# A change to a kernel

A Trainium2 kernel in Tile for eight cores. Each change is traced through the code before it is run; then its result is given, and at the end why.

## The inputs

From the reference program:

~~~python
kernel_name = 'mk_adaln_d1_jaxref_r8_d2fa8e'
~~~

The reference program's inputs, by name, type and shape, before any split over the cores:

~~~text
L0_attn_x: bfloat16 [2, 512, 256]
L0_attn_w_qkv: bfloat16 [256, 768]
L0_attn_w_o: bfloat16 [256, 256]
L0_attn_dw1: bfloat16 [256, 1, 4, 128]
L0_attn_qkw: bfloat16 [1, 4, 128, 4, 16]
L0_attn_dd_w: bfloat16 [256, 1, 64]
L0_ffn_router_w: bfloat16 [256, 8]
L0_ffn_gate_w: bfloat16 [8, 256, 256]
L0_ffn_up_w: bfloat16 [8, 256, 256]
L0_ffn_down_w: bfloat16 [8, 256, 256]
L0_ffn_shared_gate_w: bfloat16 [256, 256]
L0_ffn_shared_up_w: bfloat16 [256, 256]
L0_ffn_shared_down_w: bfloat16 [256, 256]
L0_c: bfloat16 [2, 256]
L0_wmod: bfloat16 [256, 1536]
~~~

## The kernel

This version passes the check below.

~~~python
import numpy as np
from concourse import mybir, bass
from concourse.libnrt import PhysicalAddress, get_dma_mask_from_physical, logical_to_physical_core_id
F32 = mybir.dt.float32
F16 = mybir.dt.float16
BF = mybir.dt.bfloat16
U32 = mybir.dt.uint32
ACTF = mybir.ActivationFunctionType
ALU = mybir.AluOpType
AX = mybir.AxisListType
POOL = mybir.EngineType.Pool
NODE = 128
def input_shard_spec():
    return {"L0_attn_x": ("core_a", ("core_b", "hbm"), None), "L0_c": ("core_a", None)}
def peers(arm):
    base = (arm.logical - arm.logical % 8) % NODE
    return arm.logical % 8, [
        logical_to_physical_core_id(base + r, arm.node_id_4, trn_type="TRN2") for r in range(8)
    ]
def send(src_phys, dst_phys, mask, src, dst, sem):
    legal = get_dma_mask_from_physical(src_phys, dst_phys)
    mask &= legal
    pa = PhysicalAddress.from_phys(dst_phys)
    return bass.RemoteDMATransfer(
        dma_engine_mask=mask, srcs=[src], dsts=[bass.Dst(dst, rid=pa.rid, pnc=pa.pnc, write_sem=sem)]
    )
def bc(ap, axis, n):
    u = ap.unsqueeze(axis)
    shape = list(u.shape)
    shape[axis] = n
    return u.to_broadcast(shape)
def kernel(tc, ins, outs):
    nc = tc.nc
    with (
        tc.sbuf_pool(name="sb", bufs=1) as sb,
        tc.sbuf_pool(name="wk", bufs=2) as wk,
        tc.sbuf_pool(name="wk4", bufs=4) as wk4,
        tc.psum_pool(name="ps", bufs=1) as ps,
    ):
        got = [
            sb.tile([128, 4, 512], F16, name="rq"),
            sb.tile([128, 4, 128], F16, name="rA"),
            sb.tile([128, 4, 128], F16, name="rB"),
            sb.tile([128, 4, 256], F16, name="ro"),
            sb.tile([128, 8, 256], BF, name="fin"),
            sb.tile([128, 4, 256], F16, name="rv"),
        ]
        zz = sb.tile([128, 512], F16, name="zz")
        ones = sb.tile([128, 128], F32, name="ones")
        nc.gpsimd.memset(ones[:], 1.0)
        nc.vector.memset(got[4][:, 0:5, :], 0.0)
        nc.gpsimd.memset(got[4][:, 5:8, :], 0.0)
        nc.vector.memset(zz[:], 0.0)
        with tc.collective(replica_groups=[list(range(8))], shared_outs=[t[:] for t in got], sems=6) as cc:
            with tc.manual_schedule():
                body(tc, nc, cc, ins, outs, sb, wk, wk4, ps, got, zz, ones)
def body(tc, nc, cc, ins, outs, sb, wk, wk4, ps, got, zz, ones):
    pe, dve, act, pool, sp = nc.tensor, nc.vector, nc.scalar, nc.gpsimd, nc.sync
    rq, rA, rB, ro, fin, rv = got
    x, c = ins["L0_attn_x"], ins["L0_c"]
    psL = lambda: ps.tile([128, 512], F32, tag="L", bufs=3, name="psL")
    psU = lambda: ps.tile([128, 512], F32, tag="U", bufs=2, name="psU")
    psO = lambda: ps.tile([128, 512], F32, tag="O", bufs=2, name="psO")
    psM = lambda: ps.tile([128, 512], F32, tag="M", bufs=1, name="psM")
    xt = sb.tile([128, 256], BF, name="xt")
    cT = sb.tile([128, 2], BF, name="cT")
    wmod = sb.tile([128, 2, 1536], BF, name="wmod")
    dw1 = sb.tile([128, 2, 512], BF, name="dw1")
    wqkv = sb.tile([128, 2, 768], BF, name="wqkv")
    qkw = sb.tile([128, 4, 64], BF, name="qkw")
    ddw = sb.tile([128, 2, 64], BF, name="ddw")
    wo = sb.tile([128, 2, 256], BF, name="wo")
    rw = sb.tile([128, 2, 8], BF, name="rw")
    wmv = ins["L0_wmod"][:, :].rearrange("(k p) f -> p k f", p=128)
    sp.dma_start(out=xt[:], in_=x[0])
    with nc.allow_non_contiguous_dma(reason="tiny"):
        act.dma_start(out=cT[:], in_=c[0].rearrange("(k p) -> p k", p=128))
    sp.dma_start(out=wmod[:, :, 0:512], in_=wmv[:, :, 0:512])
    act.dma_start(out=dw1[:], in_=ins["L0_attn_dw1"][:, :, :, :].rearrange("(k p) g c f -> p k (g c f)", p=128))
    wqv = ins["L0_attn_w_qkv"][:, :].rearrange("(k p) f -> p k f", p=128)
    with nc.allow_non_contiguous_dma(reason="half rows"):
        sp.dma_start(out=wqkv[:, :, 512:768], in_=wqv[:, :, 512:768])
        sp.dma_start(out=wqkv[:, :, 0:512], in_=wqv[:, :, 0:512])
    with nc.allow_non_contiguous_dma(reason="small rows"):
        sp.dma_start(out=qkw[:], in_=ins["L0_attn_qkw"][0].rearrange("c k i n -> k c (i n)"))
        sp.dma_start(out=ddw[:], in_=ins["L0_attn_dd_w"][:, 0, :].rearrange("(k p) m -> p k m", p=128))
        sp.dma_start(out=rw[:], in_=ins["L0_ffn_router_w"][:, :].rearrange("(k p) f -> p k f", p=128))
    sp.dma_start(out=wo[:], in_=ins["L0_attn_w_o"][:, :].rearrange("(k p) f -> p k f", p=128))
    sp.dma_start(out=wmod[:, :, 512:1536], in_=wmv[:, :, 512:1536])
    def warm(n, cols=512):
        t = psM()
        for _ in range(n):
            pe.matmul(t[:, 0:cols], lhsT=zz[:, 0:128], rhs=zz[:, 0:cols], start=True, stop=True)
    warm(6)
    mhalf = sb.tile([128, 4], F32, name="mhalf")
    id32 = sb.tile([128, 128], F32, name="id32")
    idf = sb.tile([128, 128], F16, name="idf")
    idb = sb.tile([128, 128], BF, name="idb")
    cm = sb.tile([128, 512], BF, name="cm")
    iot = sb.tile([128, 8], U32, name="iot")
    onef = sb.tile([128, 128], F16, name="onef")
    scr = sb.tile([128, 1], F32, name="scr")
    Sel = sb.tile([128, 8, 128], F16, name="Sel")
    eps = sb.tile([128, 1], F32, name="eps")
    pool.memset(mhalf[:], -0.5)
    pool.memset(eps[:], 1e-5)
    sel = dict(pattern=[[-1, 128]], base=0, channel_multiplier=1)
    pool.affine_select(out=id32[:], in_=ones[:], compare_op=ALU.is_equal, fill=0.0, **sel)
    act.activation(scr[:], ones[:, 0:1], ACTF.Gelu_apprx_tanh)
    pool.memset(cm[:], 0.0)
    pool.affine_select(out=cm[:, 384:512], in_=cm[:, 384:512], compare_op=ALU.is_ge, fill=-1.0e30, **sel)
    pool.iota(iot[:], pattern=[[1, 8]], base=0, channel_multiplier=0, allow_small_or_imprecise_dtypes=True)
    pool.memset(onef[:], 1.0)
    sq = sb.tile([128, 4, 2, 17], F32, name="sq")
    pool.memset(sq[:, :, :, 16:17], 16e-6)
    dve.tensor_copy(idf[:], id32[:])
    dve.tensor_copy(idb[:], id32[:])
    dve.tensor_copy(Sel[:].rearrange("p a (h n) -> p a h n", n=16), bc(idf[:].rearrange("p (a n) -> p a n", n=16), 2, 8))
    def ln_stats(src, nm):
        st = sb.tile([128, 6], F32, name=nm + "st")
        mv = sb.tile([128, 2], F32, name=nm + "mv")
        rs = sb.tile([128, 1], F32, name=nm + "rs")
        dve.bn_stats(st[:], src)
        dve.bn_aggr(mv[:], st[:])
        dve.tensor_scalar(rs[:], mv[:, 1:2], 1e-5, None, ALU.add)
        pool.tensor_tensor(rs[:], rs[:], mhalf[:, 0:1], ALU.pow)
        return mv, rs
    mv1, rs1 = ln_stats(xt[:], "a")
    th = sb.tile([128, 2], F32, name="th")
    ch = sb.tile([128, 2], F32, name="ch")
    s32 = sb.tile([128, 2], F32, name="s32")
    r1 = sb.tile([128, 2], F32, name="r1")
    sp3 = sb.tile([128, 2, 3], BF, name="sp3")
    act.activation(th[:], cT[:], ACTF.Tanh, scale=0.5)
    dve.tensor_scalar(ch[:], cT[:], 0.5, None, ALU.mult)
    dve.scalar_tensor_tensor(s32[:], th[:], 1.0, ch[:], ALU.add, ALU.mult)
    dve.tensor_copy(sp3[:, :, 0], s32[:])
    xn = sb.tile([128, 256], F32, name="xn")
    dve.tensor_sub(sp3[:, :, 1], s32[:], sp3[:, :, 0])
    dve.tensor_scalar(xn[:], xt[:], mv1[:, 0:1], rs1[:], ALU.subtract, ALU.mult)
    dve.tensor_sub(r1[:], s32[:], sp3[:, :, 0])
    dve.tensor_sub(sp3[:, :, 2], r1[:], sp3[:, :, 1])
    modc = sb.tile([128, 12], F32, name="modc")
    pm = psU()
    for blk in range(4):
        for k in range(2):
            pe.matmul(pm[:, blk * 2 : blk * 2 + 2], lhsT=wmod[:, k, blk * 128 : blk * 128 + 128], rhs=sp3[:, k, 0:2],
                      start=k == 0, stop=k == 1)
    ptk = [psL(), psL()]
    for k in range(2):
        pe.transpose(ptk[k][:, 0:128], xn[:, k * 128 : (k + 1) * 128], id32[:])
    dve.tensor_reduce(modc[:, 0:4], pm[:, 0:8].rearrange("p (a b) -> p a b", b=2), AX.X, ALU.add)
    dve.tensor_scalar(modc[:, 2:4], modc[:, 2:4], 1.0, None, ALU.add)
    sa, ca, sb2, cb = modc[:, 0:2], modc[:, 2:4], modc[:, 6:8], modc[:, 8:10]
    hT = sb.tile([128, 2, 128], F16, name="hT")
    act.activation(hT[:, 0, :], ptk[0][:, 0:128], ACTF.Identity, bias=sa[:, 0:1], scale=ca[:, 0:1])
    dve.tensor_scalar(hT[:, 1, :], ptk[1][:, 0:128], ca[:, 1:2], sa[:, 1:2], ALU.mult, ALU.add)
    warm(2)
    def exchange(i, src, to=(0, 1, 2, 3)):
        for arm in tc.SwitchCoreId([POOL], n=4 * NODE):
            me, phys = peers(arm)
            gg, b = me % 4, me // 4
            cc.remote_dma_fused([
                send(phys[me], phys[b * 4 + j], 0xF << (4 * j), src(j), got[i][:, gg, :], cc.sems[i].sem)
                for j in to
            ])
    wqk = sb.tile([128, 2, 2, 256], BF, name="wqk")
    for a in range(2):
        for k in range(2):
            (pool if (a, k) == (1, 1) else dve).tensor_copy(wqk[:, k, a, :].rearrange("p (h n) -> p h n", n=16),
                                                           wqkv[:, k, a * 256 : a * 256 + 256].rearrange("p (n h) -> p h n", h=16))
    pv = psL()
    for k in range(2):
        pe.matmul(pv[:, 0:256], lhsT=hT[:, k, :], rhs=wqkv[:, k, 512:768].rearrange("p (n h) -> p h n", h=16),
                  start=k == 0, stop=k == 1)
    pay = sb.tile([128, 768], F16, name="pay")
    act.copy(pay[:, 512:768], pv[:, 0:256])
    exchange(5, lambda j: pay[:, 512:768])
    dwh = sb.tile([128, 4, 128], F16, name="dwh")
    for a in range(2):
        pt = psL()
        for ci in range(2):
            c0 = (2 * a + ci) * 128
            for k in range(2):
                pe.matmul(pt[:, ci * 128 : (ci + 1) * 128], lhsT=dw1[:, k, c0 : c0 + 128], rhs=hT[:, k, :],
                          start=k == 0, stop=k == 1)
        act.activation(dwh[:, 2 * a : 2 * a + 2, :].rearrange("p a t -> p (a t)"), pt[:, 0:256], ACTF.Gelu_apprx_tanh)
    wd = [psU(), psU()]
    pqk = [psL(), psL()]
    def proj(which):
        for j in range(2):
            for k in range(2):
                pe.matmul(pqk[which][:, j * 128 : (j + 1) * 128], lhsT=wqk[:, k, which, 128 * j : 128 * j + 128],
                          rhs=hT[:, k, :], start=k == 0, stop=k == 1)
    def dyn(a):
        for ci in (2 * a, 2 * a + 1):
            pe.matmul(wd[a][:, ci % 2 * 64 : ci % 2 * 64 + 64], lhsT=dwh[:, ci, :], rhs=qkw[:, ci, :],
                      start=True, stop=True)
    proj(0)
    dyn(0)
    proj(1)
    dyn(1)
    pdd = psO()
    for k in range(2):
        pe.matmul(pdd[:, 0:64], lhsT=hT[:, k, :], rhs=ddw[:, k, :], start=k == 0, stop=k == 1)
    warm(12)
    dd = sb.tile([128, 2, 2, 16], F32, name="dd")
    act.activation(pay[:, 0:256], pqk[0][:, 0:256], ACTF.Copy, scale=0.25)
    act.copy(pay[:, 256:512], pqk[1][:, 0:256])
    act.activation(dd[:].rearrange("p a b m -> p (a b m)"), pdd[:, 0:64], ACTF.Tanh)
    W = [w[:, 0:128].rearrange("p (c i n) -> p c i n", i=4, n=16) for w in wd]
    Am = sb.tile([128, 4, 2, 2, 64], F16, name="Am")
    ss = sb.tile([128, 4, 2], F32, name="ss")
    rr = sb.tile([128, 4, 2], F32, name="rr")
    w1 = sb.tile([128, 4, 2, 16], F32, name="w1")
    w2 = sb.tile([128, 4, 2, 16], F32, name="w2")
    pr = [[sb.tile([128, 2, 16, 16], F32, name=f"pr{a}{i}") for i in range(2)] for a in range(2)]
    tt = [sb.tile([128, 2, 256], F32, name=f"tt{a}") for a in range(2)]
    def rms(a):
        cs = slice(2 * a, 2 * a + 2)
        dve.tensor_copy(w1[:, cs], W[a][:, :, 0:2, :])
        dve.tensor_mul(sq[:, cs, :, 0:16], w1[:, cs], w1[:, cs])
        dve.tensor_reduce(ss[:, cs], sq[:, cs], AX.X, ALU.add)
        dve.tensor_scalar(w2[:, cs], W[a][:, :, 2:4, :], 4.0, None, ALU.mult)
    def rpow(a, i):
        cs = slice(2 * a, 2 * a + 2)
        pool.tensor_tensor(rr[:, cs, i], ss[:, cs, i], mhalf[:, 0:2], ALU.pow)
    def outer(a, i):
        cs = slice(2 * a, 2 * a + 2)
        u1, u2 = w1[:, cs, i, :], w2[:, cs, i, :]
        o_, i_ = (u2, u1) if a == 0 else (u1, u2)
        dve.tensor_mul(pr[a][i][:], bc(o_, 3, 16), bc(i_, 2, 16))
    def mix1(a):
        for ci in range(2):
            act.activation(tt[a][:, ci, :], pr[a][1][:, ci].rearrange("p m n -> p (m n)"), ACTF.Copy,
                           scale=rr[:, 2 * a + ci, 1:2])
            dg = tt[a][:, ci, 0:256:17]
            pool.tensor_add(dg, dg, dd[:, a, ci])
    def mix0(a):
        for ci in range(2):
            dve.scalar_tensor_tensor(Am[:, :, a, ci, :], pr[a][0][:, ci].rearrange("p (g m) n -> p g (m n)", g=4),
                                     rr[:, 2 * a + ci, 0:1], tt[a][:, ci, :].rearrange("p (g f) -> p g f", g=4),
                                     ALU.mult, ALU.add)
    rms(0)
    rpow(0, 1)
    exchange(0, lambda j: pay[:, 0:512])
    rpow(0, 0)
    outer(0, 1)
    dve.tensor_scalar(dd[:, :, 0, :], dd[:, :, 0, :], 1.0, None, ALU.add)
    outer(0, 0)
    mix1(0)
    act.activation(scr[:], ones[:, 0:1], ACTF.Exp)
    rms(1)
    rpow(1, 1)
    mix0(0)
    outer(1, 1)
    AT = sb.tile([128, 4, 128], F16, name="AT")
    pa = [psL(), psL()]
    for j in range(4):
        pe.matmul(pa[j // 2][:, j % 2 * 128 : j % 2 * 128 + 128], lhsT=Am[:, j, 0].rearrange("p c f -> p (c f)"),
                  rhs=idf[:], start=True, stop=True)
    pm = psO()
    for blk in range(4, 12):
        for k in range(2):
            pe.matmul(pm[:, blk * 3 : blk * 3 + 3], lhsT=wmod[:, k, blk * 128 : blk * 128 + 128],
                      rhs=sp3[:, k, :], start=k == 0, stop=k == 1)
    warm(5)
    act.copy(AT[:, 0:2].rearrange("p j t -> p (j t)"), pa[0][:, 0:256])
    dve.tensor_copy(AT[:, 2:4].rearrange("p j t -> p (j t)"), pa[1][:, 0:256])
    exchange(1, lambda j: AT[:, j, :])
    rpow(1, 0)
    outer(1, 0)
    mix1(1)
    mix0(1)
    dve.tensor_reduce(modc[:, 4:12], pm[:, 12:36].rearrange("p (a b) -> p a b", b=3), AX.X, ALU.add)
    dve.tensor_scalar(modc[:, 8:10], modc[:, 8:10], 1.0, None, ALU.add)
    exchange(2, lambda j: Am[:, j, 1].rearrange("p c f -> p (c f)"))
    cc.wait_inc(cc.sems[5], 16, acquire=[rv[:]])
    cc.wait_inc(cc.sems[0], 16, acquire=[rq[:]])
    cc.wait_inc(cc.sems[1], 16, acquire=[rA[:]])
    qT = lambda r, j: rq[:, r, j * 128 : (j + 1) * 128]
    kT = lambda r, j: rq[:, r, 256 + j * 128 : 384 + j * 128]
    kT_ = lambda n, j: rq[:, 0:n, 256 + j * 128 : 384 + j * 128]
    vv = lambda r: rv[:, r, :]
    kx = sb.tile([128, 2, 4, 512], F16, name="kx")
    qx = [sb.tile([128, 2, 4, 128], F16, name=f"qx{r}") for r in range(4)]
    vx = [sb.tile([128, 4, 256], F16, name=f"vx{r}") for r in range(4)]
    op = sb.tile([128, 4, 256], F16, name="op")
    ats = {}
    def selp(r, ci, ps_=psM, on_dve=False):
        pa = ps_()
        for m in range(4):
            pe.matmul(pa[:, m * 128 : (m + 1) * 128], lhsT=Sel[:, ci * 4 + m, :], rhs=rA[:, r, :],
                      start=True, stop=True)
        at = wk4.tile([128, 4, 128], F16, name="at")
        (dve.tensor_copy if on_dve else act.copy)(at[:].rearrange("p m t -> p (m t)"), pa[:])
        ats[r, ci] = at
    def mult(r, ci, eng1=dve):
        src, dst = ((qT, qx[r][:, :, :, :]), (kT, kx[:, :, :, r * 128 : (r + 1) * 128]))[ci]
        for j in range(2):
            (eng1 if j else dve).tensor_mul(dst[:, j], bc(src(r, j), 1, 4), ats[r, ci][:])
    def buildv(r, n, eng):
        eng.tensor_mul(
            vx[r][:, n, :].rearrange("p (h m) -> p h m", m=16),
            vv(r).rearrange("p (h m) -> p h m", m=16), bc(rB[:, r, 64 + n * 16 : 80 + n * 16], 1, 16))
    def selh(r, ci, h, ps_, on_dve=False):
        pa = ps_()
        for m in range(2):
            pe.matmul(pa[:, m * 128 : (m + 1) * 128], lhsT=Sel[:, ci * 4 + 2 * h + m, :], rhs=rA[:, r, :],
                      start=True, stop=True)
        at = sb.tile([128, 2, 128], F16, tag="ah", bufs=8, name="ah")
        (dve.tensor_copy if on_dve else act.copy)(at[:].rearrange("p m t -> p (m t)"), pa[:, 0:256])
        ats[r, ci, h] = at
    def multh(r, ci, h, split=False):
        hs = slice(2 * h, 2 * h + 2)
        dst = (qx[r][:, :, hs, :], kx[:, :, hs, r * 128 : (r + 1) * 128])[ci]
        src = rq[:, r, ci * 256 : ci * 256 + 256].rearrange("p (j t) -> p j t", j=2)
        at = ats[r, ci, h]
        for eng, js in ((dve, slice(0, 1)), (pool, slice(1, 2))) if split else ((dve, slice(0, 2)),):
            n = js.stop - js.start
            eng.tensor_mul(dst[:, js], bc(src[:, js], 2, 2), bc(at[:], 1, n))
    class Item:
        pass
    plan = [(0, (0, 1), 0), (1, (0, 1), 1), (1, (2, 3), 1)] + [(2, (n,), 2) for n in range(4)]
    plan += [(3, (n,), 3) for n in range(4)] + [(0, (2, 3), 4)]
    part0 = sb.tile([128, 256], F16, name="part0")
    items = []
    for i, (r, hs_, g) in enumerate(plan):
        t = Item()
        t.r, t.hs, t.g, t.na = r, hs_, g, len(hs_)
        t.ext, t.nb, t.w = (r + 1) * 128, r + 1, (r + 1) * 128 * len(hs_)
        t.first = i == 0 or plan[i - 1][2] != g
        t.last = i == len(plan) - 1 or plan[i + 1][2] != g
        items.append(t)
    def logits(t, parts=(0, 1)):
        if 0 in parts:
            t.pl = psL()
        for a, n in enumerate(t.hs):
            c0 = a * t.ext
            for j in range(2) if 0 in parts else ():
                pe.matmul(t.pl[:, c0 : c0 + t.ext], lhsT=qx[t.r][:, j, n, :], rhs=kT_(t.nb, j), start=j == 0, stop=False)
            for j in range(2) if 1 in parts else ():
                pe.matmul(t.pl[:, c0 : c0 + t.ext], lhsT=qT(t.r, j), rhs=kx[:, j, n, 0 : t.ext], start=False, stop=j == 1)
        t.ng = wk4.tile([128, 2], F32, name="ng")
        t.su = wk4.tile([128, 2], F32, name="su")
        t.P = wk4.tile([128, 512], F16, name="P")
    def rowmax(t):
        t.ml = wk4.tile([128, 512], F32, name="ml")
        for a in range(t.na):
            cs = slice(a * t.ext, (a + 1) * t.ext)
            dve.tensor_tensor_reduce(t.ml[:, cs], t.pl[:, cs], cm[:, 512 - t.ext : 512], -1.0, 3.0e38, ALU.add, ALU.min,
                                     t.ng[:, a : a + 1])
    def expo(t):
        for a in range(t.na):
            cs = slice(a * t.ext, (a + 1) * t.ext)
            act.activation(t.P[:, cs], t.ml[:, cs], ACTF.Exp, bias=t.ng[:, a : a + 1], scale=-1.0,
                           accum_out=t.su[:, a : a + 1])
    def diag(t):
        ri = wk4.tile([128, 2], F32, name="ri")
        dve.reciprocal(ri[:, 0 : t.na], t.su[:, 0 : t.na])
        t.dg = wk4.tile([128, 2, 128], F16, name="dg")
        pool.affine_select(out=t.dg[:, 0 : t.na, :], in_=bc(ri[:, 0 : t.na], 2, 128), compare_op=ALU.is_equal,
                           fill=0.0, pattern=[[0, t.na], [-1, 128]], base=0, channel_multiplier=1)
    def transp(t):
        pp = psM()
        for a in range(t.na):
            for b in range(t.nb):
                bs = slice(a * t.ext + b * 128, a * t.ext + (b + 1) * 128)
                pe.matmul(pp[:, bs], lhsT=t.P[:, bs], rhs=t.dg[:, a, :], start=True, stop=True)
        t.PT = wk4.tile([128, 512], F16, name="PT")
        act.copy(t.PT[:, 0 : t.w], pp[:, 0 : t.w])
    def pv_(t):
        t.pu = psU()
        t.o = psO()[:, 0:256] if t.first else items[items.index(t) - 1].o
        if t.g == 4:
            pe.matmul(t.o, lhsT=idf[:], rhs=part0[:], start=True, stop=False)
        mm = []
        for a, n in enumerate(t.hs):
            for b in range(t.nb):
                bs = slice(a * t.ext + b * 128, a * t.ext + (b + 1) * 128)
                mm.append((0, t.pu[:, a * 256 : a * 256 + 256], t.PT[:, bs], vv(b), b == 0, b == t.nb - 1))
                for j in range(2):
                    js = slice(j * 128, (j + 1) * 128)
                    mm.append((1, t.o[:, js], vx[b][:, n, js], t.PT[:, bs],
                               t.first and a == 0 and b == 0 and j == 0 and t.g != 4, False))
        if t.g == 4:
            mm.sort(key=lambda m: m[0])
        for _, o_, l_, r_, st_, sp_ in mm:
            pe.matmul(o_, lhsT=l_, rhs=r_, start=st_, stop=sp_)
    def zmul(t):
        t.Z = wk4.tile([128, 2, 256], F16, name="Z")
        n0 = t.hs[0]
        for h in ((slice(0, 1), slice(1, 2)) if t.g == 4 else (slice(0, t.na),)):
            n = h.stop - h.start
            dve.tensor_mul(
                t.Z[:, h, :].rearrange("p a (h m) -> p a h m", m=16),
                t.pu[:, h.start * 256 : h.stop * 256].rearrange("p (a h m) -> p a h m", a=n, m=16),
                bc(rB[:, t.r, (n0 + h.start) * 16 : (n0 + h.stop) * 16].rearrange("p (a m) -> p a m", m=16), 2, 16))
        t.zs = [t.Z[:, a, :] for a in range(t.na)]
        if not t.first:
            t.zs = items[items.index(t) - 1].zs + t.zs
        while t.g != 4 and not (t.g == 3 and t.last) and len(t.zs) > 1:
            zs = wk4.tile([128, 256], F16, name="zs")
            dve.tensor_add(zs[:], t.zs[0], t.zs[1])
            t.zs = [zs[:]] + t.zs[2:]
    def zadd(t):
        if not t.last:
            return
        for i, z in enumerate(t.zs):
            for j in range(2):
                js = slice(j * 128, (j + 1) * 128)
                pe.matmul(t.o[:, js], lhsT=z[:, js], rhs=idf[:], start=False, stop=i == len(t.zs) - 1 and j == 1)
        act.copy(part0[:] if t.g == 0 else op[:, t.r, :], t.o)
    gate = sb.tile([128, 2, 2], F32, name="gate")
    gt = sb.tile([128, 2, 2], F32, name="gt")
    wor = sb.tile([128, 2, 256], F16, name="wor")
    woT = sb.tile([128, 2, 256], F16, name="woT")
    gab = sb.tile([128, 256], F32, name="gab")
    rgab = sb.tile([128, 256], F32, name="rgab")
    dgb = sb.tile([128, 2, 128], F16, name="dgb")
    dgr = sb.tile([128, 2, 128], F16, name="dgr")
    rgb = sb.tile([128, 2], F32, name="rgb")
    ga, gb = gate[:, 0, :], gate[:, 1, :]
    def side1():
        raw = modc[:].rearrange("p (a b) -> p a b", a=2)[:, :, 4:6]
        pool.tensor_scalar(gt[:], raw, 0.0, 0.5, ALU.is_ge, ALU.mult)
        pool.tensor_scalar(gate[:], raw, 0.25, None, ALU.max)
        pool.tensor_tensor(gt[:], gt[:], gate[:], ALU.add)
        pool.tensor_scalar(gate[:], raw, -0.25, -0.25, ALU.min, ALU.add)
        pool.tensor_tensor(gate[:], gt[:], gate[:], ALU.add)
    def side2():
        dve.reciprocal(rgb[:], gb)
        for k in range(2):
            act.activation(wor[:, k, :].rearrange("p (h n) -> p h n", n=16),
                           wo[:, k, :].rearrange("p (n h) -> p h n", h=16), ACTF.Copy, scale=ga[:, k : k + 1])
            pool.affine_select(out=dgb[:, k, :], in_=gb[:, k : k + 1].to_broadcast([128, 128]),
                               compare_op=ALU.is_equal, fill=0.0, **sel)
            pool.affine_select(out=dgr[:, k, :], in_=rgb[:, k : k + 1].to_broadcast([128, 128]),
                               compare_op=ALU.is_equal, fill=0.0, **sel)
    def side3():
        pw = psL()
        for j in range(2):
            for k in range(2):
                pe.matmul(pw[:, j * 256 + k * 128 : j * 256 + (k + 1) * 128], lhsT=wor[:, k, 128 * j : 128 * j + 128],
                          rhs=idf[:], start=True, stop=True)
        act.copy(woT[:].rearrange("p a b -> p (a b)"), pw[:])
    def side4():
        pg = psL()
        for k in range(2):
            pe.matmul(pg[:, k * 128 : (k + 1) * 128], lhsT=onef[:], rhs=dgb[:, k, :], start=True, stop=True)
        act.copy(gab[:], pg[:, 0:256])
        pr_ = psL()
        for k in range(2):
            pe.matmul(pr_[:, k * 128 : (k + 1) * 128], lhsT=onef[:], rhs=dgr[:, k, :], start=True, stop=True)
        act.copy(rgab[:], pr_[:, 0:256])
    def front(t):
        logits(t)
        rowmax(t)
        expo(t)
    vq = [(0, 0), (0, 1), (1, 0), (1, 1), (1, 2), (1, 3), (0, 2), (0, 3)] + [(r, n) for r in (2, 3) for n in range(4)]
    def vchunk(k):
        for _ in range(k):
            if vq:
                r, n = vq.pop(0)
                buildv(r, n, pool)
    I = items
    N = len(items)
    selh(0, 0, 0, psU)
    selh(0, 1, 0, psO, on_dve=True)
    selh(1, 0, 0, psU)
    selh(1, 1, 0, psO)
    selh(0, 1, 1, psM)
    selh(1, 0, 1, psL)
    selh(1, 1, 1, psL)
    selp(2, 0, psU)
    multh(0, 0, 0)
    multh(0, 1, 0, True)
    logits(I[0])
    multh(1, 0, 0)
    multh(1, 1, 0, True)
    multh(0, 1, 1)
    rowmax(I[0])
    expo(I[0])
    logits(I[1])
    cc.wait_inc(cc.sems[2], 16, acquire=[rB[:]])
    multh(1, 0, 1)
    vchunk(2)
    selp(2, 1, psO)
    multh(1, 1, 1)
    diag(I[0])
    rowmax(I[1])
    logits(I[2])
    expo(I[1])
    transp(I[0])
    mult(2, 0)
    logits(I[3], (0,))
    pv_(I[0])
    vchunk(2)
    rowmax(I[2])
    diag(I[1])
    expo(I[2])
    transp(I[1])
    mult(2, 1)
    logits(I[3], (1,))
    selp(3, 0, psL)
    zmul(I[0])
    vchunk(2)
    diag(I[2])
    rowmax(I[3])
    expo(I[3])
    extra = {
        1: [lambda: selp(3, 1)],
        2: [lambda: mult(3, 0)],
        3: [side1, lambda: mult(3, 1)],
        6: [lambda: selh(0, 0, 1, psM)],
        7: [lambda: multh(0, 0, 1), side2],
        10: [lambda: exchange(3, lambda j: op[:, j, :], (1, 2))],
    }
    wgu = sb.tile([128, 9, 2, 2, 256], BF, name="wgu")
    wdn = sb.tile([128, 9, 2, 256], BF, name="wdn")
    pool.tensor_copy(wgu[0:1, :, :, :, 0], rA[0:1, 0, 0:36].rearrange("p (a b c) -> p a b c", a=9, b=2))
    pool.tensor_copy(wdn[0:1, :, :, 0], rA[0:1, 0, 0:18].rearrange("p (a b) -> p a b", a=9))
    for j, nm in enumerate(("gate", "up")):
        for k in range(2):
            sp.dma_start(
                out=wgu[:, 0:8, k, j, :],
                in_=ins[f"L0_ffn_{nm}_w"][:, k * 128 : (k + 1) * 128, :].rearrange("e p f -> p e f"),
            )
        sp.dma_start(
            out=wgu[:, 8, :, j, :], in_=ins[f"L0_ffn_shared_{nm}_w"][:, :].rearrange("(k p) f -> p k f", p=128)
        )
    for k in range(2):
        sp.dma_start(
            out=wdn[:, 0:8, k, :],
            in_=ins["L0_ffn_down_w"][:, k * 128 : (k + 1) * 128, :].rearrange("e p f -> p e f"),
        )
    sp.dma_start(out=wdn[:, 8, :, :], in_=ins["L0_ffn_shared_down_w"][:, :].rearrange("(k p) f -> p k f", p=128))
    for i in range(1, N):
        t = I[i]
        if i + 2 < N:
            diag(I[i + 2])
        vchunk(2)
        if i >= 2:
            zmul(I[i - 1])
        if i + 3 < N:
            logits(I[i + 3])
            rowmax(I[i + 3])
        if i + 1 < N:
            transp(I[i + 1])
        if i + 3 < N:
            expo(I[i + 3])
        pv_(t)
        zadd(I[i - 1])
        for f in extra.get(i, []):
            f()
    zmul(items[-1])
    zadd(items[-1])
    exchange(3, lambda j: op[:, j, :], (0, 3))
    cc.wait_inc(cc.sems[3], 16, acquire=[ro[:]])
    side3()
    side4()
    act.activation(scr[:], ones[:, 0:1], ACTF.Sqrt)
    py = psU()
    pe.matmul(py[:, 0:256], lhsT=idb[:], rhs=xt[:], start=True, stop=False)
    warm(5)
    for s_ in range(4):
        for j in range(2):
            pe.matmul(py[:, 0:256], lhsT=ro[:, s_, j * 128 : (j + 1) * 128], rhs=woT[:, j, :], start=False,
                      stop=s_ == 3 and j == 1)
    warm(5)
    x2 = sb.tile([128, 256], F32, name="x2")
    x2g = sb.tile([128, 256], F16, name="x2g")
    xc = sb.tile([128, 256], F16, name="xc")
    st2 = sb.tile([128, 6], F32, name="st2")
    mv2 = sb.tile([128, 2], F32, name="mv2")
    rs2 = sb.tile([128, 1], F32, name="rs2")
    drs = sb.tile([128, 128], F16, name="drs")
    dve.bn_stats(st2[:], py[:, 0:256])
    dve.bn_aggr(mv2[:], st2[:])
    act.activation(rs2[:], mv2[:, 1:2], ACTF.Sqrt, bias=eps[:], scale=1.0)
    dve.tensor_scalar(xc[:], py[:, 0:256], mv2[:, 0:1], None, ALU.subtract)
    dve.reciprocal(rs2[:], rs2[:])
    dve.tensor_scalar(drs[:], idf[:], rs2[:], None, ALU.mult)
    act.copy(x2[:], py[:, 0:256])
    pool.tensor_mul(x2g[:], x2[:], rgab[:])
    h2T = sb.tile([128, 2, 128], F16, name="h2T")
    ptk = [psL(), psL()]
    for k in range(2):
        pe.matmul(ptk[k][:, 0:128], lhsT=xc[:, k * 128 : (k + 1) * 128], rhs=drs[:], start=True, stop=True)
    act.activation(h2T[:, 0, :], ptk[0][:, 0:128], ACTF.Identity, bias=sb2[:, 0:1], scale=cb[:, 0:1])
    act.activation(scr[:], ones[:, 0:1], ACTF.Tanh)
    dve.tensor_scalar(h2T[:, 1, :], ptk[1][:, 0:128], cb[:, 1:2], sb2[:, 1:2], ALU.mult, ALU.add)
    warm(2)
    plg = psL()
    for k in range(2):
        pe.matmul(plg[:, 0:8], lhsT=h2T[:, k, :], rhs=rw[:, k, :], start=k == 0, stop=k == 1)
    psh = psO()
    for j in range(2):
        for h in range(2):
            for k in range(2):
                pe.matmul(psh[:, (2 * j + h) * 128 : (2 * j + h + 1) * 128], lhsT=wgu[:, 8, k, j, h * 128 : (h + 1) * 128],
                          rhs=h2T[:, k, :], start=j == h == k == 0, stop=j == h == k == 1)
    pf = psO()
    pe.matmul(pf[:, 0:256], lhsT=idf[:], rhs=x2g[:], start=True, stop=False)
    mx = sb.tile([128, 8], F32, name="mx")
    ix = sb.tile([128, 8], U32, name="ix")
    oh = sb.tile([128, 8], F16, name="oh")
    sc = sb.tile([128, 1], F32, name="sc")
    sg = sb.tile([128, 1], F16, name="sg")
    dve.max(mx[:], plg[:, 0:8])
    act.activation(sc[:], mx[:, 0:1], ACTF.Tanh, scale=0.5)
    dve.max_index(ix[:], mx[:], plg[:, 0:8])
    dve.tensor_tensor(oh[:], iot[:], ix[:, 0:1].to_broadcast([128, 8]), ALU.is_equal)
    mb = sb.tile([128, 8, 128], F16, name="mb")
    hxe = sb.tile([128, 8, 2, 128], F16, name="hxe")
    pmk = [psL(), psL(), psM(), psL()]
    for q in range(4):
        for e in range(2):
            pe.matmul(pmk[q][:, e * 128 : (e + 1) * 128],
                      lhsT=oh[:, 2 * q + e : 2 * q + e + 1].to_broadcast([128, 128]), rhs=idf[:], start=True, stop=True)
    tsh = sb.tile([128, 256], F32, name="tsh")
    shT = sb.tile([128, 2, 128], F16, name="shT")
    sgb = sb.tile([128, 128], F32, name="sgb")
    sg2 = sb.tile([128, 128], F32, name="sg2")
    flat = lambda t: t[:].rearrange("p a b -> p (a b)")
    for k in range(2):
        dve.tensor_mul(hxe[:, 0:2, k, :], bc(h2T[:, k, :], 1, 2), pmk[0][:, 0:256].rearrange("p (e t) -> p e t", e=2))
    dve.tensor_scalar(sg[:], sc[:], 0.5, 0.5, ALU.mult, ALU.add)
    for q in (1, 2, 3, 0):
        es = slice(2 * q, 2 * q + 2)
        act.copy(mb[:, es, :].rearrange("p e t -> p (e t)"), pmk[q][:, 0:256])
        for k in range(2) if q else ():
            dve.tensor_mul(hxe[:, es, k, :], bc(h2T[:, k, :], 1, 2), mb[:, es, :])
    act.activation(tsh[:], psh[:, 0:256], ACTF.Tanh, scale=0.5)
    dve.scalar_tensor_tensor(tsh[:], tsh[:], 1.0, psh[:, 0:256], ALU.add, ALU.mult)
    dve.scalar_tensor_tensor(flat(shT), tsh[:], 0.5, psh[:, 256:512], ALU.mult, ALU.mult)
    def ffn_in(pt, j, hs, qs):
        for q in qs:
            for k in range(2):
                for e in (2 * q, 2 * q + 1):
                    for h in hs:
                        pe.matmul(pt[h][:, h * 128 : h * 128 + 128], lhsT=wgu[:, e, k, j, h * 128 : (h + 1) * 128],
                                  rhs=hxe[:, e, k, :], start=e == 0 and k == 0 and (h == 0 or pt[0] is not pt[1]),
                                  stop=e == 7 and k == 1 and h == hs[-1])
    gsc = sb.tile([128, 2, 128], F32, name="gsc")
    gs2 = sb.tile([128, 2, 128], F32, name="gs2")
    tse = sb.tile([128, 2, 128], F32, name="tse")
    hse = sb.tile([128, 2, 128], F16, name="hse")
    hxd = sb.tile([128, 2, 8, 128], F16, name="hxd")
    pgt = psU()
    ffn_in([pgt, pgt], 0, (0, 1), (0, 1))
    pss = psM()
    pe.matmul(pss[:, 0:128], lhsT=sg[:, 0:1].to_broadcast([128, 128]), rhs=idf[:], start=True, stop=True)
    act.copy(sgb[:], pss[:, 0:128])
    act.activation(sg2[:], pss[:, 0:128], ACTF.Square, scale=0.5**0.5)
    ffn_in([pgt, pgt], 0, (0, 1), (2, 3))
    for h in range(2):
        hs = slice(h * 128, (h + 1) * 128)
        dve.tensor_mul(gsc[:, h, :], pgt[:, hs], sgb[:])
        act.activation(tse[:, h, :], gsc[:, h, :], ACTF.Tanh, scale=0.5)
        dve.tensor_mul(gs2[:, h, :], pgt[:, hs], sg2[:])
    pup = [psU(), psL()]
    ffn_in(pup, 1, (0,), range(4))
    for k in range(2):
        pe.matmul(pf[:, 0:256], lhsT=shT[:, k, :], rhs=wdn[:, 8, k, :], start=False, stop=False)
    ffn_in(pup, 1, (1,), range(4))
    for h in range(2):
        dve.scalar_tensor_tensor(gs2[:, h, :], tse[:, h, :], 1.0, gs2[:, h, :], ALU.add, ALU.mult)
    for h in range(2):
        hs = slice(h * 128, (h + 1) * 128)
        dve.tensor_mul(hse[:, h, :], gs2[:, h, :], pup[h][:, hs])
        for es in (slice(0, 4), slice(4, 8)):
            dve.tensor_mul(hxd[:, h, es, :], bc(hse[:, h, :], 1, 4), mb[:, es, :])
    for k in range(2):
        for e in range(8):
            pe.matmul(pf[:, 0:256], lhsT=hxd[:, k, e, :], rhs=wdn[:, e, k, :], start=False, stop=e == 7 and k == 1)
    y = sb.tile([128, 256], BF, name="y")
    dve.tensor_mul(y[:], pf[:, 0:256], gab[:])
    for arm in tc.SwitchCoreId([POOL], n=4 * NODE):
        me, phys = peers(arm)
        cc.remote_dma_fused([send(phys[me], phys[0], 0xFFFF, y[:], fin[:, me, :], cc.sems[4].sem)])
        if me == 0:
            cc.wait_inc(cc.sems[4], 96, acquire=[fin[:]])
    sp.dma_start(out=outs[0][:, :, :].flatten_outer_dims().rearrange("(r p) d -> p r d", p=128), in_=fin[:])
~~~

## The check

Each version is built for the chip and then run in the instruction-level simulator with its race detector on. The run must end, and the outputs must be finite and agree with the reference within bounds. A version can fail by a data race, a semaphore race, a deadlock, NaN or inf, wrong values, a read of memory that it has not written, or a refusal by the build. The simulator fills memory that was never written with NaN and refuses most reads of bytes that still belong to an earlier tile. Tile gives a tile its slot at its first write; tiles of one tag take their slots in the order in which the code first writes them, while other ready work may be reordered; a deadlock over slots is found when the kernel is built.

## Change 1, to the kernel above

~~~diff
--- before.py
+++ after.py
@@ -38,12 +38,11 @@
         tc.psum_pool(name="ps", bufs=1) as ps,
     ):
         got = [
-            sb.tile([128, 4, 512], F16, name="rq"),
+            sb.tile([128, 4, 768], F16, name="rq"),
             sb.tile([128, 4, 128], F16, name="rA"),
             sb.tile([128, 4, 128], F16, name="rB"),
             sb.tile([128, 4, 256], F16, name="ro"),
             sb.tile([128, 8, 256], BF, name="fin"),
-            sb.tile([128, 4, 256], F16, name="rv"),
         ]
         zz = sb.tile([128, 512], F16, name="zz")
         ones = sb.tile([128, 128], F32, name="ones")
@@ -51,12 +50,12 @@
         nc.vector.memset(got[4][:, 0:5, :], 0.0)
         nc.gpsimd.memset(got[4][:, 5:8, :], 0.0)
         nc.vector.memset(zz[:], 0.0)
-        with tc.collective(replica_groups=[list(range(8))], shared_outs=[t[:] for t in got], sems=6) as cc:
+        with tc.collective(replica_groups=[list(range(8))], shared_outs=[t[:] for t in got], sems=5) as cc:
             with tc.manual_schedule():
                 body(tc, nc, cc, ins, outs, sb, wk, wk4, ps, got, zz, ones)
 def body(tc, nc, cc, ins, outs, sb, wk, wk4, ps, got, zz, ones):
     pe, dve, act, pool, sp = nc.tensor, nc.vector, nc.scalar, nc.gpsimd, nc.sync
-    rq, rA, rB, ro, fin, rv = got
+    rq, rA, rB, ro, fin = got
     x, c = ins["L0_attn_x"], ins["L0_c"]
     psL = lambda: ps.tile([128, 512], F32, tag="L", bufs=3, name="psL")
     psU = lambda: ps.tile([128, 512], F32, tag="U", bufs=2, name="psU")
@@ -76,12 +75,11 @@
     with nc.allow_non_contiguous_dma(reason="tiny"):
         act.dma_start(out=cT[:], in_=c[0].rearrange("(k p) -> p k", p=128))
     sp.dma_start(out=wmod[:, :, 0:512], in_=wmv[:, :, 0:512])
-    act.dma_start(out=dw1[:], in_=ins["L0_attn_dw1"][:, :, :, :].rearrange("(k p) g c f -> p k (g c f)", p=128))
     wqv = ins["L0_attn_w_qkv"][:, :].rearrange("(k p) f -> p k f", p=128)
-    with nc.allow_non_contiguous_dma(reason="half rows"):
+    act.dma_start(out=wqkv[:, :, 0:512], in_=wqv[:, :, 0:512])
+    sp.dma_start(out=dw1[:], in_=ins["L0_attn_dw1"][:, :, :, :].rearrange("(k p) g c f -> p k (g c f)", p=128))
+    with nc.allow_non_contiguous_dma(reason="small rows"):
         sp.dma_start(out=wqkv[:, :, 512:768], in_=wqv[:, :, 512:768])
-        sp.dma_start(out=wqkv[:, :, 0:512], in_=wqv[:, :, 0:512])
-    with nc.allow_non_contiguous_dma(reason="small rows"):
         sp.dma_start(out=qkw[:], in_=ins["L0_attn_qkw"][0].rearrange("c k i n -> k c (i n)"))
         sp.dma_start(out=ddw[:], in_=ins["L0_attn_dd_w"][:, 0, :].rearrange("(k p) m -> p k m", p=128))
         sp.dma_start(out=rw[:], in_=ins["L0_ffn_router_w"][:, :].rearrange("(k p) f -> p k f", p=128))
@@ -113,6 +111,8 @@
     pool.memset(onef[:], 1.0)
     sq = sb.tile([128, 4, 2, 17], F32, name="sq")
     pool.memset(sq[:, :, :, 16:17], 16e-6)
+    ddm = sb.tile([128, 4, 2, 64], F16, name="ddm")
+    pool.memset(ddm[:], 0.0)
     dve.tensor_copy(idf[:], id32[:])
     dve.tensor_copy(idb[:], id32[:])
     dve.tensor_copy(Sel[:].rearrange("p a (h n) -> p a h n", n=16), bc(idf[:].rearrange("p (a n) -> p a n", n=16), 2, 8))
@@ -152,10 +152,69 @@
     dve.tensor_reduce(modc[:, 0:4], pm[:, 0:8].rearrange("p (a b) -> p a b", b=2), AX.X, ALU.add)
     dve.tensor_scalar(modc[:, 2:4], modc[:, 2:4], 1.0, None, ALU.add)
     sa, ca, sb2, cb = modc[:, 0:2], modc[:, 2:4], modc[:, 6:8], modc[:, 8:10]
+    wqk = sb.tile([128, 2, 2, 256], BF, name="wqk")
+    def reorder(eng, a, k):
+        eng.tensor_copy(wqk[:, k, a, :].rearrange("p (h n) -> p h n", n=16),
+                        wqkv[:, k, a * 256 : a * 256 + 256].rearrange("p (n h) -> p h n", h=16))
+    reorder(pool, 0, 1)
+    reorder(dve, 0, 0)
     hT = sb.tile([128, 2, 128], F16, name="hT")
     act.activation(hT[:, 0, :], ptk[0][:, 0:128], ACTF.Identity, bias=sa[:, 0:1], scale=ca[:, 0:1])
     dve.tensor_scalar(hT[:, 1, :], ptk[1][:, 0:128], ca[:, 1:2], sa[:, 1:2], ALU.mult, ALU.add)
+    reorder(pool, 1, 1)
+    reorder(dve, 1, 0)
     warm(2)
+    dwh = sb.tile([128, 4, 128], F16, name="dwh")
+    wd = [psU(), psU()]
+    pqk = [psO(), psO()]
+    def proj(which):
+        for j in range(2):
+            for k in range(2):
+                pe.matmul(pqk[which][:, j * 128 : (j + 1) * 128], lhsT=wqk[:, k, which, 128 * j : 128 * j + 128],
+                          rhs=hT[:, k, :], start=k == 0, stop=k == 1)
+    def hidden(a, pt):
+        for ci in range(2):
+            c0 = (2 * a + ci) * 128
+            for k in range(2):
+                pe.matmul(pt[:, ci * 128 : (ci + 1) * 128], lhsT=dw1[:, k, c0 : c0 + 128], rhs=hT[:, k, :],
+                          start=k == 0, stop=k == 1)
+    def dyn(a):
+        for ci in (2 * a, 2 * a + 1):
+            pe.matmul(wd[a][:, ci % 2 * 64 : ci % 2 * 64 + 64], lhsT=dwh[:, ci, :], rhs=qkw[:, ci, :],
+                      start=True, stop=True)
+    pv, ph0, ph1 = psL(), psL(), psL()
+    proj(0)
+    hidden(0, ph0)
+    proj(1)
+    for k in range(2):
+        pe.matmul(pv[:, 0:256], lhsT=hT[:, k, :], rhs=wqkv[:, k, 512:768].rearrange("p (n h) -> p h n", h=16),
+                  start=k == 0, stop=k == 1)
+    hidden(1, ph1)
+    dyn(0)
+    pdd = psM()
+    for k in range(2):
+        pe.matmul(pdd[:, 0:64], lhsT=hT[:, k, :], rhs=ddw[:, k, :], start=k == 0, stop=k == 1)
+    dyn(1)
+    w1 = sb.tile([128, 4, 2, 16], F32, name="w1")
+    w2 = sb.tile([128, 4, 2, 16], F32, name="w2")
+    W = [w[:, 0:128].rearrange("p (c i n) -> p c i n", i=4, n=16) for w in wd]
+    dd = sb.tile([128, 2, 2, 16], F32, name="dd")
+    pay = sb.tile([128, 768], F16, name="pay")
+    dve.tensor_scalar(pay[:, 0:256], pqk[0][:, 0:256], 0.25, None, ALU.mult)
+    act.activation(dwh[:, 0:2, :].rearrange("p a t -> p (a t)"), ph0[:, 0:256], ACTF.Gelu_apprx_tanh)
+    dve.tensor_copy(pay[:, 256:512], pqk[1][:, 0:256])
+    act.copy(pay[:, 512:768], pv[:, 0:256])
+    act.activation(w2[:, 0:2], W[0][:, :, 2:4, :], ACTF.Copy, scale=4.0)
+    act.activation(dwh[:, 2:4, :].rearrange("p a t -> p (a t)"), ph1[:, 0:256], ACTF.Gelu_apprx_tanh)
+    act.activation(dd[:].rearrange("p a b m -> p (a b m)"), pdd[:, 0:64], ACTF.Tanh)
+    act.activation(dd[:, :, 0, :], dd[:, :, 0, :], ACTF.Copy, bias=1.0)
+    act.activation(w2[:, 2:4], W[1][:, :, 2:4, :], ACTF.Copy, scale=4.0)
+    warm(12)
+    d0 = ddm[:].rearrange("p j c f -> p (j c f)")
+    for ci in range(2):
+        for j in range(4):
+            o0 = j * 128 + ci * 64 + 4 * j
+            pool.tensor_copy(d0[:, o0 : o0 + 52 : 17], dd[:, 0, ci, 4 * j : 4 * j + 4])
     def exchange(i, src, to=(0, 1, 2, 3)):
         for arm in tc.SwitchCoreId([POOL], n=4 * NODE):
             me, phys = peers(arm)
@@ -164,56 +223,9 @@
                 send(phys[me], phys[b * 4 + j], 0xF << (4 * j), src(j), got[i][:, gg, :], cc.sems[i].sem)
                 for j in to
             ])
-    wqk = sb.tile([128, 2, 2, 256], BF, name="wqk")
-    for a in range(2):
-        for k in range(2):
-            (pool if (a, k) == (1, 1) else dve).tensor_copy(wqk[:, k, a, :].rearrange("p (h n) -> p h n", n=16),
-                                                           wqkv[:, k, a * 256 : a * 256 + 256].rearrange("p (n h) -> p h n", h=16))
-    pv = psL()
-    for k in range(2):
-        pe.matmul(pv[:, 0:256], lhsT=hT[:, k, :], rhs=wqkv[:, k, 512:768].rearrange("p (n h) -> p h n", h=16),
-                  start=k == 0, stop=k == 1)
-    pay = sb.tile([128, 768], F16, name="pay")
-    act.copy(pay[:, 512:768], pv[:, 0:256])
-    exchange(5, lambda j: pay[:, 512:768])
-    dwh = sb.tile([128, 4, 128], F16, name="dwh")
-    for a in range(2):
-        pt = psL()
-        for ci in range(2):
-            c0 = (2 * a + ci) * 128
-            for k in range(2):
-                pe.matmul(pt[:, ci * 128 : (ci + 1) * 128], lhsT=dw1[:, k, c0 : c0 + 128], rhs=hT[:, k, :],
-                          start=k == 0, stop=k == 1)
-        act.activation(dwh[:, 2 * a : 2 * a + 2, :].rearrange("p a t -> p (a t)"), pt[:, 0:256], ACTF.Gelu_apprx_tanh)
-    wd = [psU(), psU()]
-    pqk = [psL(), psL()]
-    def proj(which):
-        for j in range(2):
-            for k in range(2):
-                pe.matmul(pqk[which][:, j * 128 : (j + 1) * 128], lhsT=wqk[:, k, which, 128 * j : 128 * j + 128],
-                          rhs=hT[:, k, :], start=k == 0, stop=k == 1)
-    def dyn(a):
-        for ci in (2 * a, 2 * a + 1):
-            pe.matmul(wd[a][:, ci % 2 * 64 : ci % 2 * 64 + 64], lhsT=dwh[:, ci, :], rhs=qkw[:, ci, :],
-                      start=True, stop=True)
-    proj(0)
-    dyn(0)
-    proj(1)
-    dyn(1)
-    pdd = psO()
-    for k in range(2):
-        pe.matmul(pdd[:, 0:64], lhsT=hT[:, k, :], rhs=ddw[:, k, :], start=k == 0, stop=k == 1)
-    warm(12)
-    dd = sb.tile([128, 2, 2, 16], F32, name="dd")
-    act.activation(pay[:, 0:256], pqk[0][:, 0:256], ACTF.Copy, scale=0.25)
-    act.copy(pay[:, 256:512], pqk[1][:, 0:256])
-    act.activation(dd[:].rearrange("p a b m -> p (a b m)"), pdd[:, 0:64], ACTF.Tanh)
-    W = [w[:, 0:128].rearrange("p (c i n) -> p c i n", i=4, n=16) for w in wd]
     Am = sb.tile([128, 4, 2, 2, 64], F16, name="Am")
     ss = sb.tile([128, 4, 2], F32, name="ss")
     rr = sb.tile([128, 4, 2], F32, name="rr")
-    w1 = sb.tile([128, 4, 2, 16], F32, name="w1")
-    w2 = sb.tile([128, 4, 2, 16], F32, name="w2")
     pr = [[sb.tile([128, 2, 16, 16], F32, name=f"pr{a}{i}") for i in range(2)] for a in range(2)]
     tt = [sb.tile([128, 2, 256], F32, name=f"tt{a}") for a in range(2)]
     def rms(a):
@@ -221,7 +233,6 @@
         dve.tensor_copy(w1[:, cs], W[a][:, :, 0:2, :])
         dve.tensor_mul(sq[:, cs, :, 0:16], w1[:, cs], w1[:, cs])
         dve.tensor_reduce(ss[:, cs], sq[:, cs], AX.X, ALU.add)
-        dve.tensor_scalar(w2[:, cs], W[a][:, :, 2:4, :], 4.0, None, ALU.mult)
     def rpow(a, i):
         cs = slice(2 * a, 2 * a + 2)
         pool.tensor_tensor(rr[:, cs, i], ss[:, cs, i], mhalf[:, 0:2], ALU.pow)
@@ -234,54 +245,56 @@
         for ci in range(2):
             act.activation(tt[a][:, ci, :], pr[a][1][:, ci].rearrange("p m n -> p (m n)"), ACTF.Copy,
                            scale=rr[:, 2 * a + ci, 1:2])
-            dg = tt[a][:, ci, 0:256:17]
-            pool.tensor_add(dg, dg, dd[:, a, ci])
+            if a == 1:
+                dg = tt[a][:, ci, 0:256:17]
+                pool.tensor_add(dg, dg, dd[:, a, ci])
     def mix0(a):
         for ci in range(2):
             dve.scalar_tensor_tensor(Am[:, :, a, ci, :], pr[a][0][:, ci].rearrange("p (g m) n -> p g (m n)", g=4),
                                      rr[:, 2 * a + ci, 0:1], tt[a][:, ci, :].rearrange("p (g f) -> p g f", g=4),
                                      ALU.mult, ALU.add)
+    exchange(0, lambda j: pay[:])
     rms(0)
     rpow(0, 1)
-    exchange(0, lambda j: pay[:, 0:512])
     rpow(0, 0)
     outer(0, 1)
-    dve.tensor_scalar(dd[:, :, 0, :], dd[:, :, 0, :], 1.0, None, ALU.add)
     outer(0, 0)
     mix1(0)
     act.activation(scr[:], ones[:, 0:1], ACTF.Exp)
+    pa = [psL(), psL()]
+    for j in range(4):
+        pe.matmul(pa[j // 2][:, j % 2 * 128 : j % 2 * 128 + 128], lhsT=ddm[:, j].rearrange("p c f -> p (c f)"),
+                  rhs=idf[:], start=j % 2 == 0, stop=False)
+    mix0(0)
     rms(1)
     rpow(1, 1)
-    mix0(0)
-    outer(1, 1)
     AT = sb.tile([128, 4, 128], F16, name="AT")
-    pa = [psL(), psL()]
     for j in range(4):
         pe.matmul(pa[j // 2][:, j % 2 * 128 : j % 2 * 128 + 128], lhsT=Am[:, j, 0].rearrange("p c f -> p (c f)"),
-                  rhs=idf[:], start=True, stop=True)
+                  rhs=idf[:], start=False, stop=j % 2 == 1)
     pm = psO()
     for blk in range(4, 12):
         for k in range(2):
             pe.matmul(pm[:, blk * 3 : blk * 3 + 3], lhsT=wmod[:, k, blk * 128 : blk * 128 + 128],
                       rhs=sp3[:, k, :], start=k == 0, stop=k == 1)
     warm(5)
-    act.copy(AT[:, 0:2].rearrange("p j t -> p (j t)"), pa[0][:, 0:256])
-    dve.tensor_copy(AT[:, 2:4].rearrange("p j t -> p (j t)"), pa[1][:, 0:256])
+    for h in range(2):
+        act.copy(AT[:, 2 * h : 2 * h + 2].rearrange("p j t -> p (j t)"), pa[h][:, 0:256])
     exchange(1, lambda j: AT[:, j, :])
+    outer(1, 1)
     rpow(1, 0)
+    mix1(1)
     outer(1, 0)
-    mix1(1)
     mix0(1)
     dve.tensor_reduce(modc[:, 4:12], pm[:, 12:36].rearrange("p (a b) -> p a b", b=3), AX.X, ALU.add)
     dve.tensor_scalar(modc[:, 8:10], modc[:, 8:10], 1.0, None, ALU.add)
     exchange(2, lambda j: Am[:, j, 1].rearrange("p c f -> p (c f)"))
-    cc.wait_inc(cc.sems[5], 16, acquire=[rv[:]])
     cc.wait_inc(cc.sems[0], 16, acquire=[rq[:]])
     cc.wait_inc(cc.sems[1], 16, acquire=[rA[:]])
     qT = lambda r, j: rq[:, r, j * 128 : (j + 1) * 128]
     kT = lambda r, j: rq[:, r, 256 + j * 128 : 384 + j * 128]
     kT_ = lambda n, j: rq[:, 0:n, 256 + j * 128 : 384 + j * 128]
-    vv = lambda r: rv[:, r, :]
+    vv = lambda r: rq[:, r, 512:768]
     kx = sb.tile([128, 2, 4, 512], F16, name="kx")
     qx = [sb.tile([128, 2, 4, 128], F16, name=f"qx{r}") for r in range(4)]
     vx = [sb.tile([128, 4, 256], F16, name=f"vx{r}") for r in range(4)]
~~~

### Trace

1. The hunks in order.
 - `rq` grows from `[128, 4, 512]` to `[128, 4, 768]`, `rv` goes, and `sems=6` becomes 5.
 - `dw1` moves to the SP queue and `wqkv[:, :, 0:512]` to the ACT queue.
 - A new tile `ddm` `[128, 4, 2, 64]` F16 is zeroed on Pool.
 - `wqk` reorders move up, two on Pool and two on DVE.
 - The projection block is rewritten: `dwh`, `wd` (tag U), `pqk` (tag O instead of L), `pv, ph0, ph1` (tag L), `pdd` (tag M instead of O). All matmuls come first, then the DVE and ACT evacuations.
 - `dd` gets its +1 on ACT, and `w2` moves to ACT.
 - Eight Pool copies put `dd[:, 0]` on the diagonals of `ddm`.
 - The exchange on semaphore 5 goes, and exchange 0 carries all of `pay`.
 - `mix1(0)` no longer adds the diagonal. `pa` accumulates `ddm` and then `Am`.
 - Both `AT` copies go to ACT, `outer(1, 1)` moves later, and `vv` reads `rq[:, r, 512:768]`.

2. Receive buffers and semaphores. `send(..., src(j), got[i][:, gg, :], ...)` with i=0 has source `pay[:]` of 768 columns and destination `rq[:, gg, :]` of 768, so the shapes agree. Each core receives from four senders, each with mask `0xF << (4 * j)`, which is the shape exchange 0 had before with `wait_inc(cc.sems[0], 16)`. Do waits on semaphore 5 remain? `cc.wait_inc(cc.sems[5], 16, acquire=[rv[:]])` is deleted, and the remaining indices are 0 to 4. `vv` is used in `buildv` and `pv_`, both after `acquire=[rq[:]]`. This closes.

3. Loads. `wqkv[:, :, 0:512]` is written from the ACT queue and `[512:768]` from SP; the columns are disjoint and the same tile names are read afterwards. The `0:512` load now lies outside the non-contiguous permission. Its last dimension is a contiguous 512-element run, like `wmod[:, :, 0:512]`, which also stands outside one. SBUF change: rq +2048 B, rv −2048 B, ddm +1024 B per partition, so a sum is not needed.

4. `reorder`. (0,1) and (1,1) go to Pool, (0,0) and (1,0) to DVE. All four `wqk` pieces are written, before `proj(0)` reads `wqk[:, k, 0, ...]` and `proj(1)` reads `wqk[:, k, 1, ...]`. Operands are SBUF only, so Pool is legal. Closed.

5. The rewritten projection block, in trace order. `dwh = sb.tile([128, 4, 128], F16, name="dwh")` only names the tile. Then come `proj(0)`, `hidden(0, ph0)`, `proj(1)`, the two `pv` matmuls, `hidden(1, ph1)`, `dyn(0)`, the `pdd` matmuls and `dyn(1)`. What does `dyn(0)` read? For ci=0: `pe.matmul(wd[0][:, 0:64], lhsT=dwh[:, 0, :], rhs=qkw[:, 0, :], ...)`; for ci=1, `dwh[:, 1, :]`. `dyn(1)` reads `dwh[:, 2, :]` and `dwh[:, 3, :]`.

6. Who writes `dwh` before that? The first write is `act.activation(dwh[:, 0:2, :]..., ph0[:, 0:256], ACTF.Gelu_apprx_tanh)`, placed after `dyn(1)`, after `w1`, `w2`, `dd` and `pay` are declared and after the DVE copy into `pay`. The second, `dwh[:, 2:4, :]`, is later still. `hidden` only fills `ph0` and `ph1` in PSUM. No memset of `dwh` exists, and no earlier loop trip could have filled it, since the body runs once.

7. Could the dependency tracker still put the Gelu first? Dependencies come from each tile's access history in traced order. At `dyn(0)` that history holds no writer of `dwh`, so the matmul gets no wait on ACT. The later Gelu meets the matmul as an earlier reader, which makes it a write after read and holds it behind the matmul. The ordering is the reverse of what the data needs. The first version had the Gelu inside the `for a in range(2)` loop, ahead of `dyn`. The suspicion leads to a failure: four matmuls read a tile with no prior write.

8. What is under those bytes? `dwh` belongs to `sb` with `bufs=1` and its own name, so no previous generation of the tag supplies data. Its slot is given at the first write, which has not occurred at `dyn(0)`. The read is therefore of unassigned or unwritten bytes; if it ran, the fill is NaN and would spread through `wd`, `w1`, `ss` and `Am`. How the builder treats a read ahead of the slot is not on the page.

9. PSUM tags. L: two `ptk` tiles, then `ph0`, `pv`, `ph1`, then two `pa`; three slots. `pv` and `ph1` reuse the `ptk` slots, whose readers (the `hT` writes) precede. The `pa` tiles wait on ACT reads of `ph0` and `pv`, which depend only on earlier PE work. U: `pm`, `wd[0]`, `wd[1]`; `wd[1]` waits for the `modc[:, 0:4]` reduce, already traced. O: `pqk` twice, then `pm`, freed by the DVE evacuations. M: `warm(2)`, `pdd`, `warm(12)`; the last waits for the ACT Tanh, whose predecessors on ACT need only `ph0`, `pv`, `wd[0]` and `ph1`, all earlier on PE. No cycle.

10. `ddm` indices. `Am` for fixed j and ci is 64 wide, index mm*16+n, with global row m=4j+mm and the diagonal at n=4j+mm, so the offset is 4j+17*mm. `o0 = j * 128 + ci * 64 + 4 * j`, slice `o0 : o0 + 52 : 17`, gives 0, 17, 34, 51. For j=3, ci=1: o0=460, last 511, inside 512. The source `dd[:, 0, ci, 4j:4j+4]` has four elements and follows both ACT writes of `dd`. Closed.

11. `pa` accumulation. j=0 has `start=True`, clearing the whole bank's bits, as the Trainium skill's PSUM page states; j=1 with `start=False` finds bits clear in columns 128:256 and overwrites. Then `Am` with `start=False` adds on both halves. Each `pa[h]` is its own bank, and PE writes land in issue order by that page. The transposed sum equals mix plus diagonal. Closed.

12. Remaining moves. `w2` and `dd` on ACT read PSUM or SBUF and write SBUF, which is legal. `w2[:, 2:4]` precedes `outer(1, ...)`, and `w1` is written in `rms` before each `outer`. `outer(1, 1)` precedes `mix1(1)`, `rpow(1, 1)` precedes it too, and `rpow(1, 0)` precedes `mix0(1)`. These close.

13. Weighing. The only fault found is the read of `dwh` by `dyn(0)` and `dyn(1)` ahead of its first write, and it holds on every schedule because the traced order fixes it. It is met before any exchange. The forecast is a failure as a read of unwritten memory; a NaN report or a build refusal over the same lines are the less likely forms.

Verdict before the run: it reads memory that it has not written, or goes out of bounds (chance of passing: 3 in 100).

### Result

The version read memory that it had not written, or went out of bounds.

~~~text
concourse.bass_interp.WorkerFailure: Worker process crashed during simulation: 1 (exit code 1), 2 (exit code 1), 3 (exit code 1), 4 (exit code 1), 5 (exit code 1), 6 (exit code 1), 7 (exit code 1), 8 (exit code 1)
Worker 1 raised RuntimeError: Attempt to read data for sbuf tensor dwh_224 (id: 46) accessed memory that's uninitialized
(The other workers' errors are in this exception's `raised`, and on stderr.)
~~~

## Trying a fix

Steps 5 to 7 found it: `dwh_224` in the message is the tile `dwh`, read uninitialized on workers 1 to 8 because `dyn(0)` and `dyn(1)` are traced ahead of both Gelu writes. Each Gelu has to stand between its `hidden` and its `dyn`.

~~~diff
--- before.py
+++ after.py
@@ -191,8 +191,10 @@
                   start=k == 0, stop=k == 1)
     hidden(1, ph1)
+    act.activation(dwh[:, 0:2, :].rearrange("p a t -> p (a t)"), ph0[:, 0:256], ACTF.Gelu_apprx_tanh)
     dyn(0)
     pdd = psM()
     for k in range(2):
         pe.matmul(pdd[:, 0:64], lhsT=hT[:, k, :], rhs=ddw[:, k, :], start=k == 0, stop=k == 1)
+    act.activation(dwh[:, 2:4, :].rearrange("p a t -> p (a t)"), ph1[:, 0:256], ACTF.Gelu_apprx_tanh)
     dyn(1)
     w1 = sb.tile([128, 4, 2, 16], F32, name="w1")
@@ -202,9 +204,7 @@
     pay = sb.tile([128, 768], F16, name="pay")
     dve.tensor_scalar(pay[:, 0:256], pqk[0][:, 0:256], 0.25, None, ALU.mult)
-    act.activation(dwh[:, 0:2, :].rearrange("p a t -> p (a t)"), ph0[:, 0:256], ACTF.Gelu_apprx_tanh)
     dve.tensor_copy(pay[:, 256:512], pqk[1][:, 0:256])
     act.copy(pay[:, 512:768], pv[:, 0:256])
     act.activation(w2[:, 0:2], W[0][:, :, 2:4, :], ACTF.Copy, scale=4.0)
-    act.activation(dwh[:, 2:4, :].rearrange("p a t -> p (a t)"), ph1[:, 0:256], ACTF.Gelu_apprx_tanh)
     act.activation(dd[:].rearrange("p a b m -> p (a b m)"), pdd[:, 0:64], ACTF.Tanh)
     act.activation(dd[:, :, 0, :], dd[:, :, 0, :], ACTF.Copy, bias=1.0)
~~~

Each half of `dwh` is now written from a filled `ph0` or `ph1` before its matmuls, so the tracker makes PE wait for ACT. Both Gelus need only earlier PE work, so no cycle over engines or PSUM slots arises, and no tile is added. The remaining risk is a fault that the early stop hid, in the `ddm` accumulation or the wider exchange 0; their indices and counts close, so a pass is likely. Chance of passing: 90 in 100.

The patched version passed the check.

The run confirms that the order of the two Gelus was the whole fault under this check; the patched version was not run on a chip. The printed message gives the read of `dwh_224` for worker 1 alone; of workers 2 to 8 it says only that they crashed, so the same cause there is likely and not shown. The patch cures it and keeps the rest of the change. It gives up some of the intended ACT order: `act.copy(pay[:, 512:768], pv[:, 0:256])`, which exchange 0 needs, now follows both Gelus. That copy could stand between them. No hunk was tested alone.

## Why change 1 failed

The deciding rule is that a read waits only for writes traced before it; a write traced later is ordered behind the read. It comes from Tile's behaviour: dependencies are taken from each tile's access history. The message does not name the instruction; the first `dyn(0)` matmul is likely.

A chip would be harmed as well (not run): the matmuls would multiply whatever SBUF held, and `wd` feeds `w1`, `w2` and the mixing weights.

The trace in hindsight. The forecast was right, and steps 5 to 7 decided it. Step 6 names one instruction wrongly: the DVE write into `pay` ahead of the first Gelu is `dve.tensor_scalar`, and `dve.tensor_copy` follows that Gelu, which changes nothing in the argument. Step 8 left open how a read ahead of the slot is treated; the message settles it as a refusal of uninitialized memory during simulation, not at the build. The patched version keeps the tags, `ddm` indices and `pa` accumulation closed in steps 9 to 11, and it passed with them.

To carry over. When a change reorders instructions, as here where matmuls were gathered into one block above the evacuations, check for each operand that an instruction reads that its writer still stands earlier in the code, since Tile takes dependencies from that order.
